# A change to a kernel

A Trainium2 kernel in raw Bass. Each change is traced through the code before it is run; then its result is given, and at the end why.

## The inputs

From the reference program:

~~~python
kernel_name = 'mk_macaron_d1_jaxref_r8_9536fc'
_drawn_inputs = setup_inputs
def setup_inputs(seed: int=0):
    np.random.seed(seed)
    _w = jnp.asarray
    def _L0_attn_setup():
        import jax, jax.numpy as jnp
        import numpy as np
        B, T, D, S = (8, 512, 256, 128)
        def _layernorm(x, gamma, beta, eps=1e-05):
            mu = jnp.mean(x, axis=-1, keepdims=True)
            var = jnp.var(x, axis=-1, keepdims=True)
            return (x - mu) * jax.lax.rsqrt(var + eps) * gamma + beta
        key = jax.random.key(seed)
        ks = jax.random.split(key, 9)
        sd = 0.02
        return {'x': jax.random.normal(ks[0], (B, T, D), dtype=jnp.float32), 'gamma': jnp.ones((D,), dtype=jnp.float32), 'beta': jnp.zeros((D,), dtype=jnp.float32), 'W_in': jax.random.normal(ks[1], (D, 3 * S), dtype=jnp.float32) * sd, 'b_in': jnp.zeros((3 * S,), dtype=jnp.float32), 'W_out': jax.random.normal(ks[2], (S, D), dtype=jnp.float32) * sd, 'b_out': jnp.zeros((D,), dtype=jnp.float32), 'W_skip': jax.random.normal(ks[3], (D, D), dtype=jnp.float32) * sd, 'b_skip': jnp.zeros((D,), dtype=jnp.float32)}
    _L0_attn_in = _L0_attn_setup()
    def _L0_ffn_setup():
        import jax, jax.numpy as jnp
        import numpy as np
        import math
        N_EMBD = 256
        N_HEAD = 16
        HEAD_DIM = N_EMBD // N_HEAD
        B, T = (2, 256)
        key = jax.random.key(seed)
        k1, k2, k3 = jax.random.split(key, 3)
        x = jax.random.normal(k1, (B, T, N_EMBD), dtype=jnp.float32)
        W_gate = jax.random.normal(k2, (N_HEAD, N_EMBD), dtype=jnp.float32) * 0.02
        W_qkv = jax.random.normal(k3, (3 * N_EMBD, N_EMBD), dtype=jnp.float32) * 0.02
        return {'x': x, 'W_gate': W_gate, 'W_qkv': W_qkv}
    _L0_ffn_in = _L0_ffn_setup()
    _d = {'L0_attn_x': _L0_attn_in['x'], 'L0_attn_gamma': _L0_attn_in['gamma'], 'L0_attn_beta': _L0_attn_in['beta'], 'L0_attn_W_in': _L0_attn_in['W_in'], 'L0_attn_b_in': _L0_attn_in['b_in'], 'L0_attn_W_out': _L0_attn_in['W_out'], 'L0_attn_b_out': _L0_attn_in['b_out'], 'L0_attn_W_skip': _L0_attn_in['W_skip'], 'L0_attn_b_skip': _L0_attn_in['b_skip'], 'L0_ffn_W_gate': _L0_ffn_in['W_gate'], 'L0_ffn_W_qkv': _L0_ffn_in['W_qkv']}
    _x0 = _d['L0_attn_x']
    _d['L0_attn_x'] = jax.random.normal(jax.random.fold_in(jax.random.key(seed), 1), (1, 2048, 256), dtype=_x0.dtype)
    del _x0
    return _d
def setup_inputs(seed=0):
    import zlib
    import numpy as np
    out = dict(_drawn_inputs(seed))
    spreads = {'L0_attn_gamma': (1.0, 0.6),
     'L0_attn_beta': (0.0, 0.8),
     'L0_attn_b_in': (0.0, 0.8),
     'L0_attn_b_out': (0.0, 0.1),
     'L0_attn_b_skip': (0.0, 0.1)}
    factors = {'L0_attn_W_in': 3.771,
     'L0_attn_W_out': 3.696,
     'L0_ffn_W_gate': 4.967,
     'L0_ffn_W_qkv': 4.142}
    for name, (base, spread) in spreads.items():
        noise = np.random.default_rng([zlib.crc32(name.encode()), seed]).standard_normal(out[name].shape)
        drawn = base * np.exp(spread * noise) if base else spread * noise
        out[name] = jnp.asarray(drawn.astype(out[name].dtype))
    for name, factor in factors.items():
        out[name] = (out[name] * factor).astype(out[name].dtype)
    return out
~~~

## The kernel

This version passes the check below. Parts that the changes do not touch are left out, as marked.

~~~python
import concourse.bass as bass
from concourse import mybir
from contextlib import ExitStack
T = 2048
D = 256
H = 16
HD = D // H
S = 128
P = 128
EPS = 1e-5
NT = T // P
QW = 512
NCH = T // QW
TC = QW // P
GH = 4
NG = H // GH
NU = NCH * NG
UW = GH * QW
DC = D // P
VW = 32
LAG = 2
RING = 3
TAIL = 3
SCALE = 1.0 / HD ** 0.5
NEG = -1e30
Q_PART = (0, 0, 1, 1, 2, 0)
K_PART = (0, 1, 0, 1, 0, 2)
KQ = HD * len(Q_PART)
KM = KQ + 2
def key_tiles(c):
    return TC * (c + 1)
def slots(c):
    return 2 * key_tiles(c)
def max_banks(c):
    return GH * TC * c + 1 + 2 * GH + GH // 2
def before(of, c):
    return NG * sum(of(i) for i in range(c))
KT_ALL, SLOT_ALL, MB_ALL = (before(f, NCH) for f in (key_tiles, slots, max_banks))
def max_pieces(c):
    banks = []
    for hh in range(GH):
        for i in range(TC):
            for cc in range(c):
                banks.append([(hh, i, cc * QW, QW, 0, cc)])
    k0 = c * QW
    banks.append([(hh, 0, k0, P, P * hh, c) for hh in range(GH)])
    for hh in range(GH):
        banks.append([(hh, 2, k0, 3 * P, 0, c)])
        banks.append([(hh, 3, k0, 4 * P, 0, c)])
        if hh % 2:
            banks.append([(h, 1, k0, 2 * P, 2 * P * (h % 2), c) for h in (hh - 1, hh)])
    assert len(banks) == max_banks(c)
    return banks
def spread(steps, fills, tail):
    out, total, done, put = [], sum(s[2] for s in steps), 0, 0
    n = max(0, fills - tail)
    for s in steps:
        out.append(s)
        done += s[2]
        while put < n and put < n * done / total:
            out.append(("max", put, 0))
            put += 1
    while put < fills:
        out.append(("max", put, 0))
        put += 1
    return out
def unit_steps(c, mc, with_row):
    steps = []
    n = key_tiles(c)
    for j in range(n):
        w = QW - P * (j if j < TC else 0)
        steps.append(("qk", (j, 0), 2 * w))
        steps.append(("qk", (j, 1), 2 * w))
        if j:
            steps.append(("pv", j - 1, 4 * w))
        if j == 1 and with_row:
            steps.append(("row", None, 0))
    steps.append(("pv", n - 1, 4 * P))
    return spread(steps, 0 if mc is None else max_banks(mc), TAIL)
def ring(steps):
    return [a if kind == "max" else kind for kind, a, _ in steps if kind in ("max", "row")]
def key_tile(c, j):
    return (TC * c + j, j) if j < TC else (j - TC, 0)
def ahead(l, c, hf):
    if hf == 0:
        return l, c, LAG
    if c < NCH - 1:
        return l, c + 1, 0
    return (l + 1, 0, 0) if l == 0 else None
def pair_steps(l, c, hf, last):
    nxt = ahead(l, c, hf)
    return unit_steps(c, nxt and nxt[1], not last)
def pairs():
    return [(2 * NCH * l + 2 * c + hf, l, c, hf) for l in range(2) for c in range(NCH) for hf in range(2)]
def side_work():
    side = {b: [] for b in range(4 * NCH)}
    side[0] = [("norm", 0, 0), ("turn", 0, 0), ("norm", 0, 1), ("heads", 0, 0), ("turn", 0, 1),
               ("keys", 0, 0), ("heads", 0, 1), ("norm", 0, 2), ("keys", 0, 1)]
    side[1] += [("turn", 0, 2), ("heads", 0, 2), ("norm", 0, 3)]
    side[2] += [("keys", 0, 2)]
    side[3] += [("turn", 0, 3), ("heads", 0, 3)]
    side[3] += [("norms", 0, 0)]
    side[4] += [("keys", 0, 3)]
    for c in range(NCH):
        at = side[2 * c + 4]
        at += [("turns", 0, c)]
        if c:
            at += [("turn", 1, c - 1)]
        at += [("gates", 0, c)]
        if c < NCH - 1:
            at += [("norms", 0, c + 1)]
        if c:
            at += [("heads", 1, c - 1)]
        at += [("branch", 0, c), ("norm", 1, c)]
        if c:
            side[2 * c + 5] += [("keys", 1, c - 1)]
    last = NCH - 1
    side[2 * last + 6] += [("turn", 1, last), ("heads", 1, last)]
    side[2 * last + 7] += [("keys", 1, last)]
    return side
SIDE = side_work()
ORDER = [s for b in sorted(SIDE) for s in SIDE[b]]
def norm_number(l, c):
    n = 0
    for kind, ll, cc in ORDER:
        if kind == "norm":
            if (ll, cc) == (l, c):
                return n
            n += 1
        elif kind == "norms":
            n += 2
    raise ValueError(l, c)
def branch_number(c):
    n = 0
    for kind, _, cc in ORDER:
        if kind == "norms":
            if cc == c:
                return n
            n += 2
        n += kind == "norm"
    raise ValueError(c)
def macaron_block(nc, x, gamma, beta, w_in, b_in, w_out, b_out, w_skip, b_skip, w_gate, w_qkv, out):
    f32, bf16 = mybir.dt.float32, mybir.dt.bfloat16
    ALU, ACT, AX = mybir.AluOpType, mybir.ActivationFunctionType, mybir.AxisListType.X
    q_scratch = nc.dram_tensor("q_scratch", (2 * NCH, 3, DC, P, QW), bf16, kind="Internal").ap()
    ctx = ExitStack()
    with ctx:
        def sb(name, shape, dt=f32):
            return ctx.enter_context(nc.sbuf_tensor(name, shape, dt))
        def pb(name, shape, dt=f32):
            return ctx.enter_context(nc.psum_tensor(name, shape, dt))
        def sem(name):
            return ctx.enter_context(nc.semaphore(name))
        x_sb = sb("x_sb", [P, NT, D])
# ... lines 155 to 167 left out
        ident = sb("ident", [P, P])
# ... lines 169 to 204 left out
        o_sb = sb("o_sb", [P, QW])
        rec = sb("rec", [P, GH * TC])
        y_att = sb("y_att", [P, GH * TC, HD])
# ... lines 208 to 218 left out
        ps_o = pb("ps_o", [P, QW])
        ps_m = ps_x[2]
        ps_ob = ps_o[:, 0:QW // 2].bitcast(bf16)
        def as_rows(bank):
            return bank[0:2 * GH * TC, 0:P // 2].bitcast(bf16)
# ... lines 224 to 267 left out
        s_oe = sem("s_oe")
        s_ot = sem("s_ot")
        s_rc = sem("s_rc")
        s_ya = sem("s_ya")
        s_xa = sem("s_xa")
# ... lines 273 to 286 left out
        def bands(c):
            return x_sb[:, TC * c:TC * c + TC, :]
        @block.sync
        def _(sp):
            for c in range(NCH):
                sp.dma_start(bands(c), x[0, c * QW:(c + 1) * QW, :].rearrange("(t p) d -> p t d", p=P))\
                    .then_inc(s_xld[c], 16)
            sp.dma_start(w_in_sb[:, :, :], w_in.rearrange("(a p) e -> p a e", p=P)).then_inc(s_wld[1], 16)
            sp.dma_start(w_skip_sb[:, :, :], w_skip.rearrange("(a p) e -> p a e", p=P)).then_inc(s_wld[1], 16)
            sp.dma_start(w_out_sb[:, :], w_out).then_inc(s_wld[1], 16)
            sp.dma_start(gamma_c[:, :], gamma.rearrange("(a p) -> p a", p=P),
                         allow_slow_non_contiguous=True).then_inc(s_wld[2], 16)
            sp.dma_start(beta_c[:, :], beta.rearrange("(a p) -> p a", p=P),
                         allow_slow_non_contiguous=True).then_inc(s_wld[2], 16)
            sp.dma_start(b_in_c[:, :], b_in.rearrange("(a p) -> p a", p=P),
                         allow_slow_non_contiguous=True).then_inc(s_wld[2], 16)
            sp.dma_start(b_out_r[:, :], b_out.partition_broadcast(P)).then_inc(s_wld[3], 16)
            sp.dma_start(b_skip_r[:, :], b_skip.partition_broadcast(P)).then_inc(s_wld[3], 16)
            def heads(l, c):
                n = NCH * l + c
                sp.wait_ge(s_q3, 2 * n + 2)
                sp.dma_start(q_scratch[n].rearrange("a b p t -> p a b t"), q_part[:, :, :, :])\
                    .then_inc(s_qw, 16)
                sp.wait_ge(s_qw, 16 * (n + 1))
                for r, part in enumerate(Q_PART):
                    for b in range(DC):
                        w = UW * NG // DC
                        o = c * UW * NG + b * w
                        sp.dma_start(
                            q_t[HD * r:HD * r + HD, o:o + w].rearrange("p (h t) -> p h t", t=QW),
                            q_scratch[n, part, b].rearrange("(h d) t -> d h t", d=HD),
                        ).then_inc(s_qt[r], 16)
            def rows_of_maxima(l, v):
                sp.wait_ge(s_mr, v + (NU * l + 1))
                sp.dma_start(q_t[KQ:KM, bass.ds(v * UW, UW)], m_row[:, :]).then_inc(s_md, 16)
            for b, l, c, hf in pairs():
                for kind, ll, cc in SIDE[b]:
                    if kind == "heads":
                        heads(ll, cc)
                if b == 0:
                    rows_of_maxima(0, 0)
                v = NG * c + 2 * hf + 1
                rows_of_maxima(l, v)
                if v + 1 < NU:
                    rows_of_maxima(l, v + 1)
                elif l == 0:
                    rows_of_maxima(1, 0)
                if l == 1 and hf == 1:
                    sp.wait_ge(s_xa, 1 + NU + NG * (c + 1))
                    sp.dma_start(out[0, c * QW:(c + 1) * QW, :].rearrange("(t p) d -> p t d", p=P),
                                 bands(c)).then_inc(s_out, 16)
            sp.wait_ge(s_out, 16 * NCH)
        @block.gpsimd
        def _(pool):
            g = nc.gpsimd
            n_own = [0]
            def own(ins):
                n_own[0] += 1
                ins.then_inc(s_pch, 1)
                pool.wait_ge(s_pch, n_own[0])
            pool.sem_inc(s_xa, 1)
            pool.sem_inc(s_md, 16)
# ... lines 349 to 360 left out
            own(g.memset(v_l[:, :, :, :], 0.0))
            g.memset(v_l[:, :, :, HD:HD + 1], 2.0).then_inc(s_const, 1)
            pool.wait_ge(s_wld[2], 48)
            own(g.tensor_scalar(b_half[:, :], b_in_c[:, 0:1], 0.5, None, ALU.mult))
            pool.wait_ge(s_wld[3], 32)
            g.tensor_tensor(b_sum[:, :], b_out_r[:, :], b_skip_r[:, :], op=ALU.add).then_inc(s_bsum, 1)
            pool.wait_ge(s_const, 1)
            pool.wait_ge(s_bsum, 1)
            def rstd_of(k):
                pool.wait_ge(s_var, k + 1)
                own(g.tensor_scalar(var[:, :], mv[:, :, 1], EPS, None, ALU.add))
                g.tensor_tensor(rstd[:, :], var[:, :], half[:, :], op=ALU.pow).then_inc(s_std, 1)
            def heads(l, c):
                n = NCH * l + c
                for b in range(DC):
                    pool.wait_ge(s_q2, 2 * n + b + 1)
                    g.tensor_tensor(q_part[:, 2, b, :], q_rest[:, b, :], q_part[:, 1, b, :],
                                    op=ALU.subtract).then_inc(s_q3, 1)
                pool.wait_ge(s_k1, n + 1)
                g.tensor_tensor(k_rest[:, :, :], kv[:, :, 0:HD], k_rows[:, :, 0:HD], op=ALU.subtract)\
                    .then_inc(s_kr, 1)
                pool.wait_ge(s_kr, n + 1)
                pool.wait_ge(s_k2, n + 1)
                g.tensor_tensor(k_rows[:, :, KQ - HD:KQ], k_rest[:, :, :], k_rows[:, :, HD:2 * HD],
                                op=ALU.subtract).then_inc(s_krow, 1)
            def unit(l, c, hf, it):
                un = NU * l + NG * c + 2 * hf + it
                for j in range(TC):
                    for hp in range(2):
                        pool.wait_ge(s_exp, it * slots(c) + (SLOT_ALL * l + before(slots, c) + 2 * hf * slots(c)
                                                             + 2 * j + hp + 3))
                        g.tensor_tensor(pace[:, 2 * j + hp:2 * j + hp + 1], half[:, 0:1], half[:, 0:1], op=ALU.add)
                        pr = probs[:, j % 2, 2 * hp:2 * hp + 2, P * j:P * j + P]
                        g.affine_select(out=pr, in_=pr, compare_op=ALU.is_ge, fill=0.0, base=0,
                                        pattern=[[0, 2], [1, P]], channel_multiplier=-1).then_inc(s_msk, 1)
                pool.wait_ge(s_ya, un + 2)
                xs = x_sb[:, TC * c:TC * c + TC, bass.ds(it * GH * HD + 2 * hf * GH * HD, GH * HD)]
                g.tensor_tensor(xs, xs, y_att[:, :, :].rearrange("p (i h) d -> p i (h d)", h=GH),
                                op=ALU.add).then_inc(s_xa, 1)
            def norm(l, c):
                rstd_of(norm_number(l, c))
            def norms(l, c):
                k = branch_number(c)
                rstd_of(k)
                rstd_of(k + 1)
            def turns(l, c):
                pool.wait_ge(s_ln, branch_number(c) + 1)
                g.tensor_tensor(bands(c), bands(c), b_sum[:, :].unsqueeze(1).to_broadcast([P, TC, D]),
                                op=ALU.add).then_inc(s_xb, 1)
            def gates(l, c):
                pool.wait_ge(s_al, c + 1)
                if c:
                    pool.wait_ge(s_h, c)
                g.tensor_scalar(keep[:, :], th[:, :], -0.5, 0.5, ALU.mult, ALU.add)
                g.tensor_scalar(alpha[:, :], th[:, :], 0.5, 0.5, ALU.mult, ALU.add).then_inc(s_kp, 1)
                pool.wait_ge(s_h, c + 1)
                pool.wait_ge(s_tc, c + 1)
                if c:
                    pool.wait_ge(s_rp, 2 * c)
                g.tensor_tensor(y_rec[:, :], hst[:, c % 2, :], tc_sb[:, :], op=ALU.mult).then_inc(s_yr, 1)
            work = {"norm": norm, "norms": norms, "turns": turns, "heads": heads, "gates": gates}
            for b, l, c, hf in pairs():
                for kind, ll, cc in SIDE[b]:
                    if kind in work:
                        work[kind](ll, cc)
                with pool.Fori(0, 2) as it:
                    unit(l, c, hf, it)
        @block.scalar
        def _(act):
            a = nc.scalar
            act.sem_inc(s_exp, 2)
            act.sem_inc(s_oe, 1)
            act.dma_start(wqkv_n[:, :, :], w_qkv.rearrange("(r p) d -> p r d", p=P)).then_inc(s_wld[0], 16)
            act.dma_start(wg_n[:, :], w_gate).then_inc(s_wld[0], 16)
            for r in range(6):
                act.wait_ge(s_wt, r + 1)
# ... lines 437 to 441 left out
            def turn(l, c):
                k = norm_number(l, c)
                n = NCH * l + c
                act.wait_ge(s_tp, k + 1)
                if n:
                    act.wait_ge(s_qp, 2 * n)
                a.activation(ut[:, 0, :], ps_s[0][:, 0, :], ACT.Copy).then_inc(s_ta, 1)
            def heads(l, c):
                n = NCH * l + c
                act.wait_ge(s_gd, n + 1)
                a.activation(ge[:, :, :], gd[:, :, :], ACT.Exp).then_inc(s_ge, 1)
# ... lines 453 to 469 left out
            def keys(l, c):
                act.wait_ge(s_ktp, NCH * l + c + 1)
                a.activation(k_tl[:, l, c * QW:(c + 1) * QW], ps_ob, ACT.Copy).then_inc(s_kt, 1)
            def row(l, v, bank):
                act.wait_ge(s_mt, v + (NU * l + 2))
                act.wait_ge(s_md, 16 * v + (16 * NU * l + 16))
                a.activation(m_row[:, :], as_rows(bank), ACT.Copy).then_inc(s_mr, 1)
            def unit(l, c, hf, it, with_row):
                s0 = SLOT_ALL * l + before(slots, c) + 2 * hf * slots(c)
                k0 = KT_ALL * l + before(key_tiles, c) + 2 * hf * key_tiles(c)
                uses = ring(pair_steps(l, c, hf, not with_row))
                for j in range(key_tiles(c)):
                    i = key_tile(c, j)[1]
                    for hp in range(2):
                        act.wait_ge(s_qk, it * slots(c) + (s0 + 2 * j + hp + 1))
                        if hp == 0:
                            act.wait_ge(s_pv, it * key_tiles(c) + (k0 + j + 1))
                        a.activation(probs[:, j % 2, 2 * hp:2 * hp + 2, P * i:QW],
                                     ps_s[hp][:, :, P * i:QW], ACT.Exp, scale=SCALE).then_inc(s_exp, 1)
                    if j == 2 and with_row:
                        row(l, it + (NG * c + 2 * hf + 1), ps_x[uses.index("row") % RING])
                act.wait_ge(s_pv, it * key_tiles(c) + (k0 + key_tiles(c) + 2))
                a.activation(o_sb[:, :], ps_o[:, :], ACT.Copy).then_inc(s_oe, 1)
            def turns(l, c):
                k = branch_number(c)
                act.wait_ge(s_tp, k + 1)
                if c:
                    act.wait_ge(s_rp, 2 * c)
                a.activation(g_xt[:, 0, :], ps_s[0][:, 0, :], ACT.Copy).then_inc(s_ta, 1)
                act.wait_ge(s_tp, k + 2)
                if c == 0:
                    act.wait_ge(s_wld[2], 48)
                else:
                    act.wait_ge(s_gp, 3 * c)
                a.activation(u2t[:, 0, :], ps_s[1][:, 0, :], ACT.Identity, scale=gamma_c[:, 0:1],
                             bias=beta_c[:, 0:1]).then_inc(s_ta, 1)
            def gates(l, c):
                act.wait_ge(s_gp, 3 * c + 1)
                if c:
                    act.wait_ge(s_kp, c)
                else:
                    act.wait_ge(s_bsum, 1)
                a.activation(th[:, :], ps_x[0][:, :], ACT.Tanh, bias=b_half[:, 0:1], scale=0.5)\
                    .then_inc(s_al, 1)
                act.wait_ge(s_gp, 3 * c + 3)
                if c:
                    act.wait_ge(s_yr, c)
                a.activation(tc_sb[:, :], ps_m[:, :], ACT.Tanh, bias=b_in_c[:, 2:3]).then_inc(s_tc, 1)
# ... lines 518 to 531 left out
        def _(dve):
# ... lines 533 to 536 left out
            def own(ins):
                n_own[0] += 1
                ins.then_inc(s_dch, 1)
                dve.wait_ge(s_dch, n_own[0])
# ... lines 541 to 553 left out
            def norm(l, c):
                n = NCH * l + c
                if l == 0:
                    dve.wait_ge(s_xld[c], 16)
                else:
                    dve.wait_ge(s_x2, 2 * c + 2)
                if n:
                    dve.wait_ge(s_tp, norm_number(*divmod(n - 1, NCH)) + 1)
                layer_norm(norm_number(l, c), bands(c), u)
            def turn(l, c):
                n = NCH * l + c
                dve.wait_ge(s_tp, norm_number(l, c) + 1)
                if n:
                    dve.wait_ge(s_qp, 2 * n)
                v_.tensor_copy(ut[:, 1, :], ps_s[0][:, 1, :]).then_inc(s_tb, 1)
            def heads(l, c):
# ... lines 570 to 588 left out
                for t in range(TC):
                    m = TC * n + t
                    dve.wait_ge(s_kvp, m + 1)
                    w = pick[:, t, :, :].rearrange("p a h -> p (a h)")
                    v_.tensor_tensor(prod[:, :].rearrange("p (g d) -> p g d", d=HD),
                                     ps_x[t % 2][:, :].rearrange("p (g d) -> p g d", d=HD),
                                     w.unsqueeze(2).to_broadcast([P, 2 * H, HD]), op=ALU.mult)\
                        .then_inc(s_kvr, 1)
                    dve.wait_ge(s_kvr, m + 1)
                    last = v_.tensor_reduce(kv[:, t, :].rearrange("p (a d) -> p a d", a=2),
                                            prod[:, :].rearrange("p (a h d) -> p a d h", a=2, h=H),
                                            axis=AX, op=ALU.add)
                    if t < TC - 1:
                        own(last)
                    else:
                        last.then_inc(s_kv, 1)
                        dve.wait_ge(s_kv, n + 1)
                    if t % 2 == 0:
                        b = t // 2
                        dve.wait_ge(s_q1, 2 * n + b + 1)
                        if n:
                            dve.wait_ge(s_q3, 2 * n)
                        v_.tensor_tensor(q_rest[:, b, :], ps_s[1][:, b, :], q_part[:, 0, b, :],
                                         op=ALU.subtract).then_inc(s_qr, 1)
            mxp_h = mxp[:, :, :].rearrange("p (h i) c -> p h i c", h=GH)
            def maxima(l, mc, mg0, it, uses):
                b0 = MB_ALL * l + before(max_banks, mc) + mg0 * max_banks(mc)
                for r, n in enumerate(uses):
                    if n == "row":
                        continue
                    dve.wait_ge(s_xmm, it * max_banks(mc) + (b0 + n + 1))
                    hh, i, _, w, _, piece = max_pieces(mc)[n][0]
                    heads = len(max_pieces(mc)[n])
                    v_.tensor_reduce(mxp_h[:, hh:hh + heads, i, piece],
                                     ps_x[r % RING][:, 0:heads * w].rearrange("p (h k) -> p h k", k=w),
                                     axis=AX, op=ALU.max).then_inc(s_xrd, 1)
            def join(l, mc, mg0, it):
                nv = NU * l + NG * mc + mg0
                b0 = MB_ALL * l + before(max_banks, mc) + mg0 * max_banks(mc)
                dve.wait_ge(s_xrd, it * max_banks(mc) + (b0 + max_banks(mc) + 2))
                v_.tensor_reduce(mxf[:, :], mxp[:, :, 0:mc + 1], axis=AX, op=ALU.max).then_inc(s_c1, 1)
                dve.wait_ge(s_c1, it + (nv + 1))
                dve.wait_ge(s_mt, it + (nv + 1))
                v_.tensor_copy(mx2[:, 0:GH * TC], mxf[:, :]).then_inc(s_c2, 1)
                dve.wait_ge(s_c2, it + (nv + 1))
                v_.tensor_tensor(mx2[:, GH * TC:], mxf[:, :], mx2[:, 0:GH * TC], op=ALU.subtract)\
                    .then_inc(s_mx, 1)
                dve.wait_ge(s_mx, it + (nv + 1))
            def unit(l, c, hf, it, last):
                un = NU * l + NG * c + 2 * hf
                nxt = ahead(l, c, hf)
                if nxt:
                    maxima(*nxt, it, ring(pair_steps(l, c, hf, last)))
                    join(*nxt, it)
                dve.wait_ge(s_ot, it + (un + 1))
                o = ps_o[:, :].rearrange("p (g e) -> p g e", e=VW)
                v_.reciprocal(rec[:, :], o[:, :, HD]).then_inc(s_rc, 1)
                dve.wait_ge(s_rc, it + (un + 1))
                dve.wait_ge(s_xa, it + (un + 1))
                v_.tensor_tensor(y_att[:, :, :], o[:, :, 0:HD],
                                 rec[:, :].unsqueeze(2).to_broadcast([P, GH * TC, HD]), op=ALU.mult)\
                    .then_inc(s_ya, 1)
                dve.wait_ge(s_ya, it + (un + 2))
            def norms(l, c):
                k = branch_number(c)
                dve.wait_ge(s_xa, 1 + NG * (c + 1))
                if c:
                    dve.wait_ge(s_tp, branch_number(c - 1) + 2)
                layer_norm(k, bands(c), u1)
                layer_norm(k + 1, u1, u2)
            def turns(l, c):
                k = branch_number(c)
                dve.wait_ge(s_tp, k + 1)
                if c:
                    dve.wait_ge(s_rp, 2 * c)
                v_.tensor_copy(g_xt[:, 1, :], ps_s[0][:, 1, :]).then_inc(s_tb, 1)
                dve.wait_ge(s_tp, k + 2)
                if c == 0:
                    dve.wait_ge(s_wld[2], 48)
                else:
                    dve.wait_ge(s_gp, 3 * c)
                v_.tensor_scalar(u2t[:, 1, :], ps_s[1][:, 1, :], gamma_c[:, 1:2], beta_c[:, 1:2],
                                 ALU.mult, ALU.add).then_inc(s_tb, 1)
            def gates(l, c):
                dve.wait_ge(s_kp, c + 1)
                dve.wait_ge(s_gp, 3 * c + 2)
                v_.scalar_tensor_tensor(inp[:, :], ps_x[1][:, :], b_in_c[:, 1:2], alpha[:, :],
                                        ALU.add, ALU.mult).then_inc(s_in, 1)
                dve.wait_ge(s_in, c + 1)
                h0 = hst[:, (c - 1) % 2, QW - 1:QW] if c else 0.0
                if c:
                    dve.wait_ge(s_yr, c)
                v_.tensor_tensor_scan(hst[:, c % 2, :], keep[:, :], inp[:, :], h0, ALU.mult, ALU.add)\
                    .then_inc(s_h, 1)
                dve.wait_ge(s_h, c + 1)
            def branch(l, c):
                dve.wait_ge(s_xb, c + 1)
                for i in range(2):
                    dve.wait_ge(s_rp, 2 * c + i + 1)
                    xs = x_sb[:, TC * c + 2 * i:TC * c + 2 * i + 2, :].rearrange("p t d -> p (t d)")
                    v_.tensor_tensor(xs, ps_s[0][:, i, :], xs, op=ALU.add).then_inc(s_x2, 1)
            work = {"norm": norm, "turn": turn, "heads": heads, "norms": norms, "turns": turns,
                    "gates": gates, "branch": branch}
            for b, l, c, hf in pairs():
                for kind, ll, cc in SIDE[b]:
                    if kind in work:
                        work[kind](ll, cc)
                if b == 0:
                    for g0 in range(LAG):
                        maxima(0, 0, g0, 0, range(max_banks(0)))
                        join(0, 0, g0, 0)
                if ahead(l, c, hf):
                    with dve.Fori(0, 2) as it:
                        unit(l, c, hf, it, False)
                else:
                    unit(l, c, hf, 0, False)
                    unit(l, c, hf, 1, True)
        @block.tensor
        def _(pe):
            mm, tr = nc.tensor.matmul, nc.tensor.transpose
            pe.sem_inc(s_pv, 2)
            pe.sem_inc(s_mt, 1)
            pe.wait_ge(s_const, 1)
            pe.wait_ge(s_wld[0], 32)
            for r in range(6):
                if r >= 2:
                    pe.wait_ge(s_wte, r - 1)
                for dc in range(DC):
                    last = tr(ps_s[r % 2][:, dc, 0:P], wqkv_n[:, r, dc * P:(dc + 1) * P], ident[:, :])
                last.then_inc(s_wt, 1)
            for dc in range(DC):
                last = tr(ps_x[0][:, dc * H:(dc + 1) * H], wg_n[:, dc * P:(dc + 1) * P], ident[0:H, 0:H])
            last.then_inc(s_wt, 1)
            pe.wait_ge(s_wte, 7)
            def transpose_rows(k, src, dst):
                pe.wait_ge(s_ln, k + 1)
                if k:
                    pe.wait_ge(s_ta, k)
                    pe.wait_ge(s_tb, k)
                for dc in range(DC):
                    for t in range(TC):
                        last = tr(dst[:, dc, t * P:(t + 1) * P], src[:, t, dc * P:(dc + 1) * P], ident[:, :])
                last.then_inc(s_tp, 1)
            def turn(l, c):
                transpose_rows(norm_number(l, c), u, ps_s[0])
# ... lines 734 to 761 left out
            def keys(l, c):
                n = NCH * l + c
                pe.wait_ge(s_krow, n + 1)
                if n:
                    pe.wait_ge(s_kt, n)
                for t in range(TC):
                    last = tr(ps_ob[:, t * P:(t + 1) * P], k_rows[:, t, :], ident_b[:, :])
                last.then_inc(s_ktp, 1)
            def max_bank(l, mc, mg0, it, n, bank):
                k_t = k_tl[:, l, :]
                for hh, i, key, w, col, piece in max_pieces(mc)[n]:
                    diag = piece == mc
                    q0 = it * UW + ((NG * mc + mg0) * UW + hh * QW + i * P)
                    last = mm(bank[:, col:col + w], q_t[0:KQ, bass.ds(q0, P)], k_t[0:KQ, key:key + w],
                              start=True, stop=not diag)
                    if diag:
                        last = mm(bank[:, col + w - P:col + w], ident_b[:, :], mask_qk[:, :],
                                  start=False, stop=True)
                last.then_inc(s_xmm, 1)
            def unit(l, c, hf, it, with_row):
                u_loc = NG * c + 2 * hf
                un = NU * l + u_loc
                s0 = SLOT_ALL * l + before(slots, c) + 2 * hf * slots(c)
                nxt = ahead(l, c, hf)
                if nxt:
                    ml, mc, mg0 = nxt
                    per = max_banks(mc)
                    b0 = MB_ALL * ml + before(max_banks, mc) + mg0 * per
                else:
                    per, b0 = 0, MB_ALL * 2
                steps = pair_steps(l, c, hf, not with_row)
                k_t, v_sb = k_tl[:, l, :], v_l[:, l, :, :]
                uses = ring(steps)
                pe.wait_ge(s_md, it * 16 + 16 * (un + 2))
                r = 0
                for kind, arg, _ in steps:
                    if kind == "qk":
                        j, hp = arg
                        kt, i = key_tile(c, j)
                        pe.wait_ge(s_exp, it * slots(c) + (s0 + 2 * j + hp + 1))
                        for hh in range(2):
                            q0 = it * UW + (u_loc * UW + (2 * hp + hh) * QW + P * i)
                            last = mm(ps_s[hp][:, hh, P * i:QW], k_t[0:KM, kt * P:(kt + 1) * P],
                                      q_t[0:KM, bass.ds(q0, QW - P * i)], start=True, stop=True)
                        last.then_inc(s_qk, 1)
                    elif kind == "pv":
                        j = arg
                        kt, i = key_tile(c, j)
                        if j < TC:
                            pe.wait_ge(s_msk, it * 2 * TC + (2 * TC * un + 2 * j + 2))
                        else:
                            pe.wait_ge(s_exp, it * slots(c) + (s0 + 2 * j + 4))
                        if j == 0:
                            pe.wait_ge(s_ya, it + (un + 1))
                        for hh in range(GH):
                            last = mm(ps_o[VW * hh:VW * hh + VW, P * i:QW], v_sb[:, kt, :],
                                      probs[:, j % 2, hh, P * i:QW], start=j == 0, stop=j == key_tiles(c) - 1)
                        last.then_inc(s_pv, 1)
                    else:
                        if r < RING:
                            pe.wait_ge(s_xrd, it * per + (b0 + 2))
                        elif uses[r - RING] == "row":
                            pe.wait_ge(s_mr, it + (un + 2))
                        else:
                            pe.wait_ge(s_xrd, it * per + (b0 + uses[r - RING] + 3))
                        if kind == "row":
                            pe.wait_ge(s_mx, it + (un + 2))
                            tr(as_rows(ps_x[r % RING]), mx2[:, :], ident_b[:, :]).then_inc(s_mt, 1)
                        else:
                            max_bank(ml, mc, mg0, it, arg, ps_x[r % RING])
                        r += 1
                pe.wait_ge(s_oe, it + (un + 2))
                if with_row:
                    pe.wait_ge(s_mr, it + (un + 2))
                for i in range(TC):
                    last = tr(ps_o[:, i * P:(i + 1) * P], o_sb[:, i * P:(i + 1) * P], ident[:, :])
                last.then_inc(s_ot, 1)
            def turns(l, c):
                k = branch_number(c)
                transpose_rows(k, u1, ps_s[0])
                transpose_rows(k + 1, u2, ps_s[1])
            def gates(l, c):
                k = branch_number(c)
                pe.wait_ge(s_ta, k + 2)
                pe.wait_ge(s_tb, k + 2)
                if c == 0:
                    pe.wait_ge(s_wld[1], 48)
                for b, bank in enumerate((ps_x[0], ps_x[1], ps_m)):
                    for dc in range(DC):
                        last = mm(bank[:, :], w_in_sb[:, dc, b * S:(b + 1) * S], u2t[:, dc, :],
                                  start=dc == 0, stop=dc == DC - 1)
                    last.then_inc(s_gp, 1)
            def gates_read(c):
                pe.wait_ge(s_al, c + 1)
                pe.wait_ge(s_in, c + 1)
                pe.wait_ge(s_tc, c + 1)
            def branch(l, c):
                pe.wait_ge(s_yr, c + 1)
                for t in range(TC):
                    o = ps_s[0][:, t // 2, (t % 2) * D:(t % 2 + 1) * D]
                    mm(o, y_rec[:, t * P:(t + 1) * P], w_out_sb[:, :], start=True, stop=False)
                    mm(o, g_xt[:, 0, t * P:(t + 1) * P], w_skip_sb[:, 0, :], start=False, stop=False)
                    last = mm(o, g_xt[:, 1, t * P:(t + 1) * P], w_skip_sb[:, 1, :], start=False, stop=True)
                    if t % 2:
                        last.then_inc(s_rp, 1)
            def leave(kind, l, c):
                n = NCH * l + c
                if kind in ("turn", "turns"):
                    k = norm_number(l, c) if kind == "turn" else branch_number(c) + 1
                    pe.wait_ge(s_ta, k + 1)
                    pe.wait_ge(s_tb, k + 1)
                elif kind == "heads":
                    pe.wait_ge(s_gd, n + 1)
                    pe.wait_ge(s_kvr, TC * (n + 1))
                    pe.wait_ge(s_qr, 2 * (n + 1))
                elif kind == "keys":
                    pe.wait_ge(s_kt, n + 1)
                elif kind == "gates":
                    gates_read(c)
                elif kind == "branch":
                    pe.wait_ge(s_x2, 2 * c + 2)
            work = {"turn": turn, "heads": heads, "keys": keys, "turns": turns, "gates": gates,
                    "branch": branch}
            for b, l, c, hf in pairs():
                if any(kind in work for kind, _, _ in SIDE[b]) and b:
                    un = NU * l + NG * c + 2 * hf
                    s0 = SLOT_ALL * l + before(slots, c) + 2 * hf * slots(c)
                    pe.wait_ge(s_exp, s0 + 2)
                    if any(kind == "keys" for kind, _, _ in SIDE[b]):
                        pe.wait_ge(s_ya, un + 1)
                    nxt = ahead(l, c, hf)
                    if nxt:
                        ml, mc, mg0 = nxt
                        pe.wait_ge(s_xrd, MB_ALL * ml + before(max_banks, mc) + mg0 * max_banks(mc) + 2)
                done = []
                for kind, ll, cc in SIDE[b]:
                    if kind in work:
                        if kind == "heads":
                            for k2, _, c2 in done:
                                if k2 == "gates":
                                    gates_read(c2)
                        work[kind](ll, cc)
                        done.append((kind, ll, cc))
                for kind, ll, cc in done:
                    leave(kind, ll, cc)
                nxt = ahead(l, c, hf)
                if b == 0:
                    for r in range(len(Q_PART)):
                        pe.wait_ge(s_qt[r], 16 * DC)
                    for g0 in range(LAG):
                        for n in range(max_banks(0)):
                            pe.wait_ge(s_xrd, g0 * max_banks(0) + 2 + max(0, n + 1 - RING))
                            max_bank(0, 0, g0, 0, n, ps_x[n % RING])
                    pe.wait_ge(s_mx, 1)
                    pe.wait_ge(s_xrd, LAG * max_banks(0) + 2)
                    tr(as_rows(ps_x[max_banks(0) % RING]), mx2[:, :], ident_b[:, :]).then_inc(s_mt, 1)
                    pe.wait_ge(s_mr, 1)
                if nxt and nxt[2] == 0:
                    n = NCH * nxt[0] + nxt[1]
                    pe.wait_ge(s_kt, n + 1)
                    for r in range(len(Q_PART)):
                        pe.wait_ge(s_qt[r], 16 * DC * (n + 1))
                if nxt:
                    with pe.Fori(0, 2) as it:
                        unit(l, c, hf, it, True)
                else:
                    unit(l, c, hf, 0, True)
                    unit(l, c, hf, 1, False)
_INS = ['L0_attn_x', 'L0_attn_gamma', 'L0_attn_beta', 'L0_attn_W_in', 'L0_attn_b_in', 'L0_attn_W_out',
        'L0_attn_b_out', 'L0_attn_W_skip', 'L0_attn_b_skip', 'L0_ffn_W_gate', 'L0_ffn_W_qkv']
_OUTS = [((1, T, D), 'float32')]
def kernel(**inputs):
    import numpy as _np
    import concourse.bacc as _bacc
    from concourse import mybir as _mybir
    from concourse.bass_utils import run_bass_kernel_spmd as _run
    nc = _bacc.Bacc("TRN2", target_bir_lowering=False, num_devices=1)
    arrays, args = {}, []
    for name in _INS:
        a = _np.ascontiguousarray(inputs[name])
        arrays[f"in_{name}_dram"] = a
        args.append(nc.dram_tensor(f"in_{name}_dram", a.shape, _mybir.dt.from_np(a.dtype), kind="ExternalInput").ap())
    for i, (shape, dtype) in enumerate(_OUTS):
        dt = _mybir.dt.from_np(_np.dtype(dtype))
        args.append(nc.dram_tensor(f"out_{i}_dram", shape, dt, kind="ExternalOutput").ap())
    macaron_block(nc, *args)
    r = _run(nc, [arrays], core_ids=[0])
    got = tuple(r.results[0][f"out_{i}_dram"] for i in range(len(_OUTS)))
    return got[0]
~~~

## The check

Each version is built for the chip and then run in the instruction-level simulator with its race detector on. The run must end, and the outputs must be finite and agree with the reference within bounds. A version can fail by a data race, a semaphore race, a deadlock, NaN or inf, wrong values, a read of memory that it has not written, or a refusal by the build. The simulator fills memory that was never written with NaN and refuses most reads of bytes that still belong to an earlier tile.

## Change 1, to the kernel above

~~~diff
--- before.py
+++ after.py
@@ -71,6 +71,8 @@
         w = QW - P * (j if j < TC else 0)
         steps.append(("qk", (j, 0), 2 * w))
         steps.append(("qk", (j, 1), 2 * w))
+        if j == 0:
+            steps.append(("finish", None, 0))
         if j:
             steps.append(("pv", j - 1, 4 * w))
         if j == 1 and with_row:
@@ -79,6 +81,14 @@
     return spread(steps, 0 if mc is None else max_banks(mc), TAIL)
 def ring(steps):
     return [a if kind == "max" else kind for kind, a, _ in steps if kind in ("max", "row")]
+def banks_by_finish(steps):
+    early, late, r, passed = [], [], 0, False
+    for kind, a, _ in steps:
+        if kind == "max":
+            (late if passed else early).append((r, a))
+        passed = passed or kind == "finish"
+        r += kind in ("max", "row")
+    return early, late
 def key_tile(c, j):
     return (TC * c + j, j) if j < TC else (j - TC, 0)
 def ahead(l, c, hf):
@@ -383,7 +393,15 @@
                 pool.wait_ge(s_k2, n + 1)
                 g.tensor_tensor(k_rows[:, :, KQ - HD:KQ], k_rest[:, :, :], k_rows[:, :, HD:2 * HD],
                                 op=ALU.subtract).then_inc(s_krow, 1)
-            def unit(l, c, hf, it):
+            def add_outputs(l, c, hf, it):
+                pool.wait_ge(s_ya, it + (NU * l + NG * c + 2 * hf + 1))
+                if hf or not isinstance(it, int):
+                    pass
+                t0, dt, g0, dg = (TC * c, 0, 1, 1) if hf else (TC * ((c - 1) % NCH), TC * (1 if c else 1 - NCH), NG - 1, 1 - NG)
+                xs = x_sb[:, bass.ds(it * dt + t0, TC), bass.ds(it * (dg * GH * HD) + g0 * GH * HD, GH * HD)]
+                g.tensor_tensor(xs, xs, y_att[:, :, :].rearrange("p (i h) d -> p i (h d)", h=GH),
+                                op=ALU.add).then_inc(s_xa, 1)
+            def unit(l, c, hf, it, first):
                 un = NU * l + NG * c + 2 * hf + it
                 for j in range(TC):
                     for hp in range(2):
@@ -393,10 +411,8 @@
                         pr = probs[:, j % 2, 2 * hp:2 * hp + 2, P * j:P * j + P]
                         g.affine_select(out=pr, in_=pr, compare_op=ALU.is_ge, fill=0.0, base=0,
                                         pattern=[[0, 2], [1, P]], channel_multiplier=-1).then_inc(s_msk, 1)
-                pool.wait_ge(s_ya, un + 2)
-                xs = x_sb[:, TC * c:TC * c + TC, bass.ds(it * GH * HD + 2 * hf * GH * HD, GH * HD)]
-                g.tensor_tensor(xs, xs, y_att[:, :, :].rearrange("p (i h) d -> p i (h d)", h=GH),
-                                op=ALU.add).then_inc(s_xa, 1)
+                    if j == 0 and not first:
+                        add_outputs(l, c, hf, it)
             def norm(l, c):
                 rstd_of(norm_number(l, c))
             def norms(l, c):
@@ -423,8 +439,13 @@
                 for kind, ll, cc in SIDE[b]:
                     if kind in work:
                         work[kind](ll, cc)
-                with pool.Fori(0, 2) as it:
-                    unit(l, c, hf, it)
+                if b == 0:
+                    unit(l, c, hf, 0, True)
+                    unit(l, c, hf, 1, False)
+                else:
+                    with pool.Fori(0, 2) as it:
+                        unit(l, c, hf, it, False)
+            add_outputs(2, 0, 0, 0)
         @block.scalar
         def _(act):
             a = nc.scalar
@@ -613,9 +634,7 @@
             mxp_h = mxp[:, :, :].rearrange("p (h i) c -> p h i c", h=GH)
             def maxima(l, mc, mg0, it, uses):
                 b0 = MB_ALL * l + before(max_banks, mc) + mg0 * max_banks(mc)
-                for r, n in enumerate(uses):
-                    if n == "row":
-                        continue
+                for r, n in uses:
                     dve.wait_ge(s_xmm, it * max_banks(mc) + (b0 + n + 1))
                     hh, i, _, w, _, piece = max_pieces(mc)[n][0]
                     heads = len(max_pieces(mc)[n])
@@ -634,21 +653,27 @@
                 v_.tensor_tensor(mx2[:, GH * TC:], mxf[:, :], mx2[:, 0:GH * TC], op=ALU.subtract)\
                     .then_inc(s_mx, 1)
                 dve.wait_ge(s_mx, it + (nv + 1))
-            def unit(l, c, hf, it, last):
-                un = NU * l + NG * c + 2 * hf
-                nxt = ahead(l, c, hf)
-                if nxt:
-                    maxima(*nxt, it, ring(pair_steps(l, c, hf, last)))
-                    join(*nxt, it)
-                dve.wait_ge(s_ot, it + (un + 1))
+            def finish(un, it):
+                dve.wait_ge(s_ot, it + un)
                 o = ps_o[:, :].rearrange("p (g e) -> p g e", e=VW)
                 v_.reciprocal(rec[:, :], o[:, :, HD]).then_inc(s_rc, 1)
-                dve.wait_ge(s_rc, it + (un + 1))
-                dve.wait_ge(s_xa, it + (un + 1))
+                dve.wait_ge(s_rc, it + un)
+                dve.wait_ge(s_xa, it + un)
                 v_.tensor_tensor(y_att[:, :, :], o[:, :, 0:HD],
                                  rec[:, :].unsqueeze(2).to_broadcast([P, GH * TC, HD]), op=ALU.mult)\
                     .then_inc(s_ya, 1)
-                dve.wait_ge(s_ya, it + (un + 2))
+                dve.wait_ge(s_ya, it + (un + 1))
+            def unit(l, c, hf, it, first, last):
+                un = NU * l + NG * c + 2 * hf
+                nxt = ahead(l, c, hf)
+                early, late = banks_by_finish(pair_steps(l, c, hf, last))
+                if nxt:
+                    maxima(*nxt, it, early)
+                if not first:
+                    finish(un, it)
+                if nxt:
+                    maxima(*nxt, it, late)
+                    join(*nxt, it)
             def norms(l, c):
                 k = branch_number(c)
                 dve.wait_ge(s_xa, 1 + NG * (c + 1))
@@ -695,14 +720,15 @@
                         work[kind](ll, cc)
                 if b == 0:
                     for g0 in range(LAG):
-                        maxima(0, 0, g0, 0, range(max_banks(0)))
+                        maxima(0, 0, g0, 0, list(enumerate(range(max_banks(0)))))
                         join(0, 0, g0, 0)
-                if ahead(l, c, hf):
+                if b == 0 or not ahead(l, c, hf):
+                    unit(l, c, hf, 0, b == 0, False)
+                    unit(l, c, hf, 1, False, b > 0)
+                else:
                     with dve.Fori(0, 2) as it:
-                        unit(l, c, hf, it, False)
-                else:
-                    unit(l, c, hf, 0, False)
-                    unit(l, c, hf, 1, True)
+                        unit(l, c, hf, it, False, False)
+            finish(2 * NU, 0)
         @block.tensor
         def _(pe):
             mm, tr = nc.tensor.matmul, nc.tensor.transpose
@@ -778,7 +804,12 @@
                         last = mm(bank[:, col + w - P:col + w], ident_b[:, :], mask_qk[:, :],
                                   start=False, stop=True)
                 last.then_inc(s_xmm, 1)
-            def unit(l, c, hf, it, with_row):
+            def finish(un, it):
+                pe.wait_ge(s_oe, it + (un + 1))
+                for i in range(TC):
+                    last = tr(ps_o[:, i * P:(i + 1) * P], o_sb[:, i * P:(i + 1) * P], ident[:, :])
+                last.then_inc(s_ot, 1)
+            def unit(l, c, hf, it, first, with_row):
                 u_loc = NG * c + 2 * hf
                 un = NU * l + u_loc
                 s0 = SLOT_ALL * l + before(slots, c) + 2 * hf * slots(c)
@@ -817,6 +848,9 @@
                             last = mm(ps_o[VW * hh:VW * hh + VW, P * i:QW], v_sb[:, kt, :],
                                       probs[:, j % 2, hh, P * i:QW], start=j == 0, stop=j == key_tiles(c) - 1)
                         last.then_inc(s_pv, 1)
+                    elif kind == "finish":
+                        if not first:
+                            finish(un, it)
                     else:
                         if r < RING:
                             pe.wait_ge(s_xrd, it * per + (b0 + 2))
@@ -830,12 +864,8 @@
                         else:
                             max_bank(ml, mc, mg0, it, arg, ps_x[r % RING])
                         r += 1
-                pe.wait_ge(s_oe, it + (un + 2))
                 if with_row:
                     pe.wait_ge(s_mr, it + (un + 2))
-                for i in range(TC):
-                    last = tr(ps_o[:, i * P:(i + 1) * P], o_sb[:, i * P:(i + 1) * P], ident[:, :])
-                last.then_inc(s_ot, 1)
             def turns(l, c):
                 k = branch_number(c)
                 transpose_rows(k, u1, ps_s[0])
@@ -888,7 +918,7 @@
                     s0 = SLOT_ALL * l + before(slots, c) + 2 * hf * slots(c)
                     pe.wait_ge(s_exp, s0 + 2)
                     if any(kind == "keys" for kind, _, _ in SIDE[b]):
-                        pe.wait_ge(s_ya, un + 1)
+                        pe.wait_ge(s_oe, un + 1)
                     nxt = ahead(l, c, hf)
                     if nxt:
                         ml, mc, mg0 = nxt
@@ -921,12 +951,13 @@
                     pe.wait_ge(s_kt, n + 1)
                     for r in range(len(Q_PART)):
                         pe.wait_ge(s_qt[r], 16 * DC * (n + 1))
-                if nxt:
+                if b == 0 or not nxt:
+                    unit(l, c, hf, 0, b == 0, True)
+                    unit(l, c, hf, 1, False, b == 0)
+                else:
                     with pe.Fori(0, 2) as it:
-                        unit(l, c, hf, it, True)
-                else:
-                    unit(l, c, hf, 0, True)
-                    unit(l, c, hf, 1, False)
+                        unit(l, c, hf, it, False, True)
+            finish(2 * NU, 0)
 _INS = ['L0_attn_x', 'L0_attn_gamma', 'L0_attn_beta', 'L0_attn_W_in', 'L0_attn_b_in', 'L0_attn_W_out',
         'L0_attn_b_out', 'L0_attn_W_skip', 'L0_attn_b_skip', 'L0_ffn_W_gate', 'L0_ffn_W_qkv']
 _OUTS = [((1, T, D), 'float32')]
~~~

### Trace

1. The hunks, in order.
 - `unit_steps`: adds a zero-weight `("finish", None, 0)` step after the two `qk` steps of j=0.
 - `banks_by_finish`: new; splits ring entries (r, bank) into early and late.
 - Pool `add_outputs`: new; waits s_ya, reads y_att, writes x_sb at two computed offsets, increments s_xa. The add leaves the end of Pool `unit`, and runs after the j=0 masks of the next unit.
 - Pool loop: b=0 is unrolled, and a final `add_outputs(2, 0, 0, 0)` follows.
 - DVE `maxima`: takes (r, n) pairs.
 - DVE `finish(un, it)`: s_ot, rec, s_rc, s_xa, y_att, s_ya; called in the next unit between early and late maxima, and once after the loop.
 - DVE prelude: passes an enumerated list; b=0 is unrolled.
 - PE `finish`: s_oe wait, transposes o_sb into ps_o, s_ot; called at the new step and once at the end.
 - PE side work: the keys guard changes from s_ya to s_oe.
 - PE loop: b=0 is unrolled.
 - `side_work`, the SP stream, ACT `unit`, DVE `norms` and `branch` have no hunk.

2. Step list. For c=0, n=4: qk(0,0), qk(0,1), finish, qk(1,0), qk(1,1), pv0, row, and so on. The new step weighs 0, so `total` and `done` keep their values. `ring` filters on "max" and "row", so `uses.index("row")` on ACT and `uses[r - RING]` on PE are unaltered. `banks_by_finish` increments r on "max" and "row" alike, so r matches the PE bank index. That part agrees.

3. Counts around the deferred finish. s_oe starts at 1 through `act.sem_inc(s_oe, 1)`; after the copy of unit 0 it is 2. PE in unit 1 waits `it + (un + 1)` = 2 with b=0, un=0, it=1. s_ot then becomes 1, and DVE waits `it + un` = 1. s_rc becomes 1, awaited at 1. s_xa is 1 from Pool's `sem_inc`, awaited at 1. For a middle unit, 8: s_oe ≥ 9, s_ot ≥ 8, s_xa ≥ 8 (adds of units 0..6). For the last, `finish(2 * NU, 0)`: 2·NU = 32, so s_oe ≥ 33 and s_ot ≥ 32. These targets are consistent. The initial s_ya increment is in a left-out line; the old DVE wait `it + (un + 2)` after unit un implies a start of 1, and the new `it + (un + 1)` one unit later means the same count.

4. Is ps_o or o_sb overwritten early? pv at j=0 of unit un waits `s_ya, it + (un + 1)`, which now comes from the finish of unit un−1 inside the same unit. PE reaches its transposes before pv0, and DVE needs only early maxima before its finish. Those maxima correspond to banks PE issues before its own finish step. ACT's next o_sb copy waits for the unit's pv steps, which follow s_ya. No cycle arises inside one unit. The keys guard `s_oe, un + 1` lets PE write ps_ob once ACT has copied ps_o to o_sb, and the later transposes follow `leave("keys")`, which waits s_kt. That closes.

5. Addresses in `add_outputs`. For hf=1 the target is chunk c, groups 1 and 2. For hf=0, it=0 gives chunk c−1, group 3; it=1 gives chunk c, group 0. At c=0: t0=12, dt=−12, so it=1 gives band 0. At c=2: t0=4, dt=4, giving 4 then 8. The column is 3·64=192 for it=0, and 192−192=0 for it=1. The final call hits bands 12..15, columns 192..255, the last unit of layer 1. All lie in bounds. The operands are SBUF only, which Pool may access. The `if hf or not isinstance(it, int): pass` does nothing.

6. Who else waits on s_xa, now that each add moves one unit later? DVE `norms(l, c)` waits `1 + NG * (c + 1)`; SP's output store waits `1 + NU + NG * (c + 1)`. Before the change, unit un was added within unit un; now it is added within unit un+1. Where is each waiter placed relative to that unit?

7. `side[3] += [("norms", 0, 0)]`: b=3 is l=0, c=1, hf=1, with units 6 and 7. The wait is s_xa ≥ 5, needing adds of units 0..3. Unit 3's finish happens in unit 4, the it=0 trip of b=2. DVE passed that before b=3. This one has room.

8. `side[2 * c + 4]` with c=0 appends `("norms", 0, 1)`, since `c < NCH - 1`. So `side[4]` holds norms(0, 1). b=4 decodes as l=0, c=2, hf=0, with units 8 and 9. The wait is `1 + NG * 2` = 9: the initial 1 plus adds of units 0..7.

9. Which adds can have run then? Unit 7 is it=1 of b=3. In that trip DVE calls `finish(6, 1)`, which processes unit 6: s_ot ≥ 7, s_ya raised for unit 6. Pool likewise adds unit 6's output there. So s_xa can reach 1 + 7 = 8. Unit 7's y_att comes only from `finish(8, 0)`, in the first trip of b=4's `Fori`.

10. DVE order in the loop body: first `for kind, ll, cc in SIDE[b]: ... work[kind](ll, cc)`, then the units. So DVE stops in norms(0, 1) at s_xa ≥ 9, ahead of the `finish(8, 0)` that would write y_att. Could Pool add unit 7 otherwise? `add_outputs(0, 2, 0, it=0)` waits s_ya ≥ 9, and the only printed increment after the start is DVE's multiply in `finish`; eight finishes (units 0..7) are needed, and seven have run. Pool also sits in b=4's side work first: for example `turns(0, 0)` and then `norms`, whose `rstd_of` waits s_var from DVE's layer_norm (left out).

11. Could the count be offset by some other increment of s_xa? The printed ones are Pool's `sem_inc(s_xa, 1)` and the one in `add_outputs`. In the earlier code the same wait meant eight adds, and all eight were issued in b=0..3 without needing b=4. The count itself is therefore right, and what changed is the position of the eighth add. A left-out extra increment would have made the earlier norms read an incomplete x_sb.

12. Could another path release DVE? Each engine has its own instruction stream, and the VectorE queue is strict FIFO by the Trainium skill's PSUM page; a wait at the head blocks DVE's later instructions. PE and ACT do not write y_att. The cycle is DVE norms(0, 1) → Pool add of unit 7 → s_ya = 9 → DVE `finish(8, 0)` → after DVE norms(0, 1).

13. Remaining places. norms(0, 2) at side[6] (c=3, hf=0) and norms(0, 3) at side[8] (l=1, c=0, hf=0) have the same fault: waits of 13 and 17, with unit 11's or 15's finish in the units after them. SP's store wait in l=1 for chunks 0..2 sits before SP's next b, but its last needed maxima row, `v + 1`, was already sent, so the next unit can reach its finish; for chunk 3 the final finish supplies it. DVE `heads`, `layer_norm` and parts of PE and ACT side work are left out and are not needed for the cycle.

14. Weighing. The semaphore targets, addresses and ps_o hand-off of the deferred finish close; the dynamic two-offset operand is a smaller uncertainty at build time. The fault met first and on every schedule is the circular wait at b=4, where DVE waits for an add that depends on a later DVE instruction. The forecast is a deadlock, with s_xa stuck at 8 against a wait of 9.

Verdict before the run: it deadlocks (chance of passing: 3 in 100).

### Result

The version deadlocked.

~~~text
DeadlockException: Deadlock detected!
simulate(): machine quiescent with 11 timeline(s) still parked — deadlock:
  Core 0: DVE waits for PL, PL waits for DVE.
  The program has branches, so an instruction said to be still to come may never run.
  Core 0: DVE is stuck at I-4808 (EventSemaphore, just before kernel.py:564): s_xa (Sem159) is 8 and must be >= 9. PL I-662 (TensorTensor, kernel.py:402) would add 1, but comes 17 instructions after I-631, where PL is stuck; 12 more instructions would add to it.
  Core 0: PL is stuck at I-631 (TensorScalarPtr, kernel.py:381): s_var (Sem113) is 6 and must be >= 7. DVE I-4817 (BNStatsAggregate, kernel.py:567) would add 1, but comes 8 instructions after I-4808, where DVE is stuck; 9 more instructions would add to it.
  Core 0: ACT is stuck at I-16593 (FusedRegOps, just before kernel.py:508): s_qk (Sem145) is 96 and must be >= 97. PE I-9408 (Matmult, kernel.py:835) would add 1, but comes 7 instructions after I-9379, where PE is stuck; 303 more instructions would add to it.
  Core 0: SP is stuck at I-14
~~~

## Trying a fix

Step 10 found this: DVE's stop at `s_xa` 8 against 9 is norms(0, 1), awaiting unit 7's add. Pool's stop at `s_var` 6 against 7 is its matching `rstd_of`. Step 13's siblings need the same move; `norm(1, c)` must follow to keep numbering in transpose order.

~~~diff
--- before.py
+++ after.py
@@ -119,8 +119,9 @@
         at += [("gates", 0, c)]
         if c < NCH - 1:
-            at += [("norms", 0, c + 1)]
+            side[2 * c + 5] += [("norms", 0, c + 1)]
         if c:
             at += [("heads", 1, c - 1)]
-        at += [("branch", 0, c), ("norm", 1, c)]
+        at += [("branch", 0, c)]
+        side[2 * c + 5] += [("norm", 1, c)]
         if c:
             side[2 * c + 5] += [("keys", 1, c - 1)]
~~~

norms(0, 1), (0, 2) and (0, 3) now run before pairs 5, 7 and 9, after the trips that finish and add units 7, 11 and 15. The order norms(0, c + 1), norm(1, c) still matches turns(0, c + 1), turn(1, c) in pair 2c + 6, so every number from `norm_number` stays. The risk is a left-out wait that relied on the old place, or a fault in later pairs that never ran. Passing is likely. Chance of passing: 84 in 100.

The patched version passed the check.

The pass confirms that the patch cures the circular wait, also for waits 13 and 17, and that the moved side work, whose numbers stay as they were, runs to the end. All of change 1 is kept. Given up is slack: `norms(0, c + 1)` and `norm(1, c)` start one pair later, one pair before their transposes; `norms(0, 0)` is not moved. The two moves were not tested apart, and the no-op `if hf or not isinstance(it, int)` remains. The patched version was not run on a chip.

## Why change 1 failed

The deciding rule comes from the code and the message: an in-order engine must not wait on an increment that depends on its own later instruction. The earlier kernel kept it because each unit's add sat at the end of that unit, so a chunk's adds depended on nothing that stands behind the next pair's side work in any engine's stream. The Trainium skill's PSUM page calls the VectorE queue strict FIFO, and its page on debugging hangs lists unsatisfiable waits, so a chip would hang (not run).

The trace in hindsight. The forecast of the trace was right. Steps 8 to 10 decided it, and they hold on a recount of the targets, the offsets and the s_xa values.

Step 12 draws the cycle through s_ya and `finish(8, 0)`. The message's cycle is the nearer one of step 10, with Pool held in `rstd_of` on s_var. Both are present.

Step 13's two further cases, at `side[6]` and `side[8]`, were real in the code; the patched version has them in `side[7]` and `side[9]`. Its pass settles, in the simulator, the two-offset operand and the ps_o hand-off. The start value of s_ya rested on a left-out line and was inferred; the s_var increment of DVE's side work is confirmed by the message.

To carry over. When an output step is deferred into the next loop unit, find every wait on its counter and check, in each engine's program order, that nothing on which the last increment it needs depends lies behind that wait.
